# Staging the split K operand through a DRAM bounce buffer before it is stacked in SBUF, with the waits that go with it

A Trainium2 kernel in raw Bass, reviewed for correctness before it was run.

## The reference

~~~python
import numpy as np
import jax
import jax.numpy as jnp
def _softmax(x, axis=-1):
    return jax.nn.softmax(x, axis=axis)
def _gelu(x):
    return jax.nn.gelu(x, approximate=True)
def _silu(x):
    return jax.nn.silu(x)
def _sigmoid(x):
    return jax.nn.sigmoid(x)
def _layernorm(x, axis=-1, eps=1e-05):
    m = jnp.mean(x, axis=axis, keepdims=True)
    v = jnp.var(x, axis=axis, keepdims=True)
    return (x - m) / jnp.sqrt(v + eps)
def _scatter_add(tgt, idx, src, axis=0):
    return tgt.at[idx].add(src)
def _segment_sum(src, seg, n):
    return jax.ops.segment_sum(src, seg, n)
kernel_name = 'mk_flamingo_gated_d1_seqx_r4_c88f54'
def setup_inputs(seed: int=0):
    np.random.seed(seed)
    _w = jnp.asarray
    def _rec_inputs():
        import jax
        import jax.numpy as jnp
        _rk = jax.random.key(seed)
        x = -0.0005207 + 1.001 * jax.random.normal(jax.random.fold_in(_rk, 1), (32, 112, 256), jnp.float32)
        _lenS = 112 - jax.random.randint(jax.random.fold_in(_rk, 7), (32,), 0, max(1, 112 // 4) + 1, jnp.int32)
        _lenS2 = 375 - jax.random.randint(jax.random.fold_in(_rk, 8), (32,), 0, max(1, 375 // 4) + 1, jnp.int32)
        _ctx_1024P = jax.random.normal(jax.random.fold_in(_rk, 11), (32, 16, 256), jnp.float32)
        _ctx_1024c = jax.random.dirichlet(jax.random.fold_in(_rk, 511), 0.3 * jnp.ones((16,), jnp.float32), (32, 375))
        _ctx_1024t = jnp.einsum('bsk,bkd->bsd', _ctx_1024c, _ctx_1024P)
        _ctx_1024t = _ctx_1024t * jax.lax.rsqrt(jnp.mean(jnp.square(_ctx_1024t)) + 1e-12) * 0.953939
        ctx_1024 = -0.000514642 + 1.00011 * (_ctx_1024t + 0.3 * jax.random.normal(jax.random.fold_in(_rk, 611), (32, 375, 256), jnp.float32))
        _g = jax.random.normal(jax.random.fold_in(_rk, 9001), (2, 1), jnp.float32)
        _g = jnp.sign(_g) * jnp.maximum(jnp.abs(_g), 1.0) + (_g == 0) * 1.0
        g_xattn = _g[0]
        g_ffn = _g[1]
        return (x, ctx_1024, g_xattn, g_ffn)
    x, ctx_1024, g_xattn, g_ffn = _rec_inputs()
    def _L0_xattn_setup():
        import jax, jax.numpy as jnp
        import numpy as np
        import math
        B, S, D, H = (1, 512, 256, 16)
        DK = D // H
        DH = 64
        LOG_T_MIN = math.log(0.1)
        LOG_T_MAX = math.log(10.0)
        def _linear(x, W, b):
            return x @ W.T + b
        key = jax.random.key(seed)
        ks = jax.random.split(key, 20)
        p = 0.02
        return {'query': jax.random.normal(ks[0], (B, S, D), jnp.float32), 'key': jax.random.normal(ks[1], (B, S, D), jnp.float32), 'value': jax.random.normal(ks[2], (B, S, D), jnp.float32), 'Wq': jax.random.normal(ks[3], (D, D), jnp.float32) * p, 'bq': jax.random.normal(ks[4], (D,), jnp.float32) * p, 'Wk': jax.random.normal(ks[5], (D, D), jnp.float32) * p, 'bk': jax.random.normal(ks[6], (D,), jnp.float32) * p, 'Wv': jax.random.normal(ks[7], (D, D), jnp.float32) * p, 'bv': jax.random.normal(ks[8], (D,), jnp.float32) * p, 'Wo': jax.random.normal(ks[9], (D, D), jnp.float32) * p, 'bo': jax.random.normal(ks[10], (D,), jnp.float32) * p, 'w1': jax.random.normal(ks[11], (DH, 3), jnp.float32) * 0.3, 'b1': jax.random.normal(ks[12], (DH,), jnp.float32) * 0.1, 'w2': jax.random.normal(ks[13], (DH, DH), jnp.float32) * 0.1, 'b2': jax.random.normal(ks[14], (DH,), jnp.float32) * 0.1, 'w3': jax.random.normal(ks[15], (1, DH), jnp.float32) * 0.1, 'b3': jnp.full((1,), (LOG_T_MIN + LOG_T_MAX) / 2, jnp.float32)}
    _L0_xattn_all = _L0_xattn_setup()
    _L0_xattn_in = {k: v for k, v in _L0_xattn_all.items() if k in ('Wq', 'bq', 'Wk', 'bk', 'Wv', 'bv', 'Wo', 'bo', 'w1', 'b1', 'w2', 'b2', 'w3', 'b3')}
    del _L0_xattn_all
    def _L0_ffn_setup():
        import jax, jax.numpy as jnp
        import numpy as np
        HIDDEN = 256
        INNER = 1024
        def _weight_quant(w):
            scale = 1.0 / jnp.clip(jnp.mean(jnp.abs(w)), 1e-05)
            wq = jnp.clip(jnp.round(w * scale), -1.0, 1.0) / scale
            return w + jax.lax.stop_gradient(wq - w)
        def _act_quant(x):
            scale = 127.0 / jnp.clip(jnp.max(jnp.abs(x), axis=-1, keepdims=True), 1e-05)
            xq = jnp.clip(jnp.round(x * scale), -128.0, 127.0) / scale
            return x + jax.lax.stop_gradient(xq - x)
        def _bitlinear(x, w):
            return jnp.einsum('bsi,oi->bso', _act_quant(x), _weight_quant(w))
        key = jax.random.key(seed)
        k0, k1, k2, k3 = jax.random.split(key, 4)
        x = jax.random.normal(k0, (4, 512, HIDDEN), dtype=jnp.float32)
        w_gate = jax.random.normal(k1, (INNER, HIDDEN), dtype=jnp.float32) / np.sqrt(HIDDEN)
        w_up = jax.random.normal(k2, (INNER, HIDDEN), dtype=jnp.float32) / np.sqrt(HIDDEN)
        w_down = jax.random.normal(k3, (HIDDEN, INNER), dtype=jnp.float32) / np.sqrt(INNER)
        return {'x': x, 'w_gate': w_gate, 'w_up': w_up, 'w_down': w_down}
    _L0_ffn_all = _L0_ffn_setup()
    _L0_ffn_in = {k: v for k, v in _L0_ffn_all.items() if k in ('w_gate', 'w_up', 'w_down')}
    del _L0_ffn_all
    return {'x': x, 'ctx_1024': ctx_1024, 'g_xattn': g_xattn, 'g_ffn': g_ffn, 'L0_xattn_Wq': _L0_xattn_in['Wq'], 'L0_xattn_bq': _L0_xattn_in['bq'], 'L0_xattn_Wk': _L0_xattn_in['Wk'], 'L0_xattn_bk': _L0_xattn_in['bk'], 'L0_xattn_Wv': _L0_xattn_in['Wv'], 'L0_xattn_bv': _L0_xattn_in['bv'], 'L0_xattn_Wo': _L0_xattn_in['Wo'], 'L0_xattn_bo': _L0_xattn_in['bo'], 'L0_xattn_w1': _L0_xattn_in['w1'], 'L0_xattn_b1': _L0_xattn_in['b1'], 'L0_xattn_w2': _L0_xattn_in['w2'], 'L0_xattn_b2': _L0_xattn_in['b2'], 'L0_xattn_w3': _L0_xattn_in['w3'], 'L0_xattn_b3': _L0_xattn_in['b3'], 'L0_ffn_w_gate': _L0_ffn_in['w_gate'], 'L0_ffn_w_up': _L0_ffn_in['w_up'], 'L0_ffn_w_down': _L0_ffn_in['w_down']}
def reference(x, ctx_1024, g_xattn, g_ffn, L0_xattn_Wq, L0_xattn_bq, L0_xattn_Wk, L0_xattn_bk, L0_xattn_Wv, L0_xattn_bv, L0_xattn_Wo, L0_xattn_bo, L0_xattn_w1, L0_xattn_b1, L0_xattn_w2, L0_xattn_b2, L0_xattn_w3, L0_xattn_b3, L0_ffn_w_gate, L0_ffn_w_up, L0_ffn_w_down):
    import jax
    import jax.numpy as jnp
    def _L0_xattn_ref(query, key, value, Wq, bq, Wk, bk, Wv, bv, Wo, bo, w1, b1, w2, b2, w3, b3):
        import jax, jax.numpy as jnp
        import numpy as np
        import math
        B, S, D, H = (1, 512, 256, 16)
        DK = D // H
        DH = 64
        LOG_T_MIN = math.log(0.1)
        LOG_T_MAX = math.log(10.0)
        def _linear(x, W, b):
            return x @ W.T + b
        b, sq, d = query.shape
        sk = key.shape[1]
        h, dk = (H, DK)
        Q = _linear(query, Wq, bq).reshape(b, sq, h, dk).transpose(0, 2, 1, 3)
        K = _linear(key, Wk, bk).reshape(b, sk, h, dk).transpose(0, 2, 1, 3)
        V = _linear(value, Wv, bv).reshape(b, sk, h, dk).transpose(0, 2, 1, 3)
        qk = jnp.einsum('bhqd,bhkd->bhqk', Q, K)
        scores = qk / math.sqrt(dk)
        mean_sim = scores.mean(axis=(-2, -1))
        max_sim = scores.max(axis=-1).mean(axis=-1)
        probs = jax.nn.softmax(scores, axis=-1)
        entropy_proxy = jnp.var(probs, axis=-1, ddof=1).mean(axis=-1)
        feats = jnp.stack([mean_sim, max_sim, entropy_proxy], axis=-1)
        hidden = jax.nn.gelu(_linear(feats, w1, b1), approximate=False)
        hidden = jax.nn.gelu(_linear(hidden, w2, b2), approximate=False)
        log_t = jnp.clip(_linear(hidden, w3, b3), LOG_T_MIN, LOG_T_MAX)
        t = jnp.exp(log_t)[..., None]
        attn_scores = qk / (2.0 * t)
        attn = jax.nn.softmax(attn_scores, axis=-1)
        attn = jnp.nan_to_num(attn, nan=0.0)
        out = jnp.einsum('bhqk,bhkd->bhqd', attn, V)
        out = out.transpose(0, 2, 1, 3).reshape(b, sq, d)
        return _linear(out, Wo, bo)
    def _L0_ffn_ref(x, w_gate, w_up, w_down):
        import jax, jax.numpy as jnp
        import numpy as np
        HIDDEN = 256
        INNER = 1024
        def _weight_quant(w):
            scale = 1.0 / jnp.clip(jnp.mean(jnp.abs(w)), 1e-05)
            wq = jnp.clip(jnp.round(w * scale), -1.0, 1.0) / scale
            return w + jax.lax.stop_gradient(wq - w)
        def _act_quant(x):
            scale = 127.0 / jnp.clip(jnp.max(jnp.abs(x), axis=-1, keepdims=True), 1e-05)
            xq = jnp.clip(jnp.round(x * scale), -128.0, 127.0) / scale
            return x + jax.lax.stop_gradient(xq - x)
        def _bitlinear(x, w):
            return jnp.einsum('bsi,oi->bso', _act_quant(x), _weight_quant(w))
        gate = jax.nn.silu(_bitlinear(x, w_gate))
        up = _bitlinear(x, w_up)
        return _bitlinear(gate * up, w_down)
    x = x + jnp.tanh(g_xattn[0]) * _L0_xattn_ref(_layernorm(x, axis=-1), ctx_1024, ctx_1024, L0_xattn_Wq, L0_xattn_bq, L0_xattn_Wk, L0_xattn_bk, L0_xattn_Wv, L0_xattn_bv, L0_xattn_Wo, L0_xattn_bo, L0_xattn_w1, L0_xattn_b1, L0_xattn_w2, L0_xattn_b2, L0_xattn_w3, L0_xattn_b3)
    x = x + jnp.tanh(g_ffn[0]) * _L0_ffn_ref(_layernorm(x, axis=-1), L0_ffn_w_gate, L0_ffn_w_up, L0_ffn_w_down)
    return x
_drawn_inputs = setup_inputs
def setup_inputs(seed=0):
    import zlib
    import numpy as np
    out = dict(_drawn_inputs(seed))
    spreads = {}
    factors = {'L0_xattn_Wq': 8.0,
     'L0_xattn_bq': 8.0,
     'L0_xattn_Wk': 8.0,
     'L0_xattn_bk': 8.0,
     'L0_xattn_bv': 8.0,
     'L0_xattn_bo': 3.462,
     'L0_xattn_w1': 8.0,
     'L0_xattn_b1': 8.0,
     'L0_xattn_w2': 8.0,
     'L0_xattn_b2': 8.0,
     'L0_xattn_w3': 8.0}
    for name, (base, spread) in spreads.items():
        noise = np.random.default_rng([zlib.crc32(name.encode()), seed]).standard_normal(out[name].shape)
        drawn = base * np.exp(spread * noise) if base else spread * noise
        out[name] = jnp.asarray(drawn.astype(out[name].dtype))
    for name, factor in factors.items():
        out[name] = (out[name] * factor).astype(out[name].dtype)
    return out
~~~

## The kernel before

This version passed the check below.

Parts that the change does not touch are left out, as marked.

~~~python
import math
from contextlib import ExitStack
import concourse.bass as bass
from concourse import mybir
F32 = mybir.dt.float32
BF16 = mybir.dt.bfloat16
ALU = mybir.AluOpType
ACT = mybir.ActivationFunctionType
AX = mybir.AxisListType
B, SQ, SK, D = 32, 112, 375, 256
H, DK = 16, 16
P = 128
C = D // P
HG = P // DK
KC = 3
KR = SK // KC
VW = 32
F = 1024
FC = F // P
DH = 64
LOG_T_MIN, LOG_T_MAX = math.log(0.1), math.log(10.0)
EPS = 1e-5
ROUND = 1.5 * 2.0 ** 23
FLT_MAX = 3.4028234663852886e38
PARTS = 3
K_STACK = [0, 1, 2, 0, 1, 0]
STACK = len(K_STACK) * DK
MROW = STACK
SLOTS = 8
RING = 4
BACK = 20
LOOP_FROM = 6
TURNS = (B - 2 - LOOP_FROM) // RING
def attention(nc, cst, x_d, ctx_d, qbounce, res, st2):
    es = ExitStack()
    with es:
        def sb(name, shape, dt=F32):
            return es.enter_context(nc.sbuf_tensor(name, shape, dt))
        def ps(name, shape, dt=F32):
            return es.enter_context(nc.psum_tensor(name, shape, dt))
        def sem(name):
            return es.enter_context(nc.semaphore(name))
        wq, wk, wv, wo = (sb(f"w{n}_sb", [P, C, D]) for n in "qkvo")
        bq, bk = sb("bq_sb", [P, C]), sb("bk_sb", [P, C])
        bv, bo = sb("bv_sb", [P, D]), sb("bo_sb", [P, D])
        w1b = sb("w1b_sb", [P, 3, DH])
        w2t, w3b = sb("w2t_sb", [DH, DH]), sb("w3b_sb", [DH, P])
        b1, b2, b3 = sb("b1_sb", [DH, 1]), sb("b2_sb", [DH, 1]), sb("b3_sb", [P, 1])
        gx, tg = sb("gx_sb", [P, 1]), sb("tg_sb", [P, 1])
        ident, identb = sb("ident_sb", [P, P]), sb("identb_sb", [P, P], BF16)
        hmask = sb("hmask_sb", [P, HG])
        tgbo = sb("tgbo", [P, D])
        st1, mv = sb("st1", [SQ, B, 6]), sb("mv", [SQ, B, 2])
        rstd, vpe, sdev = sb("rstd", [SQ, B]), sb("vpe", [SQ, B]), sb("sdev", [SQ, B])
        ctxt = sb("ctxt", [P, RING, C, SK])
        xn, xnt = sb("xn", [SQ, D]), sb("xnt", [P, C, SQ])
        kp, qp = sb("kp", [P, 2, C, PARTS, SK], BF16), sb("qp", [P, 2, PARTS, C, SQ], BF16)
        r1k, r1q = sb("r1k", [P, C, SK]), sb("r1q", [P, C, SQ])
        kst = [sb(f"kst{i}", [MROW + PARTS, H, SK], BF16) for i in range(RING)]
        qst = [sb(f"qst{i}", [MROW + PARTS, H, SQ], BF16) for i in range(RING)]
        va = [sb(f"va{i}", [KR, KC, H, VW]) for i in range(RING)]
        sumk, sumq = sb("sumk", [P, RING, C]), sb("sumq", [P, RING, C])
        nm = sb("nm", [SQ, RING, H])
        nmp, nmr, nmt = sb("nmp", [SQ, PARTS, H], BF16), sb("nmr", [SQ, H]), sb("nmt", [PARTS * H, SQ], BF16)
        ex = sb("ex", [SQ, 4, SK])
        stats = sb("stats", [SQ, RING, H, 6])
        fa, fb, fc, fd = (sb(f"f{i}", [SQ, 2 * H]) for i in "abcd")
        prod, prodm = sb("prod", [P, 2, C]), sb("prodm", [P, 2, HG, C])
        hid1, hid2 = sb("hid1", [DH, 2 * H]), sb("hid2", [DH, 2 * H])
        lt, lt1, lt2 = (sb(x, [P, 2 * H]) for x in ("lt", "lt1", "lt2"))
        ct = sb("ct", [P, RING, H])
        pt = sb("pt", [KR, 8, KC, SQ])
        oa = sb("oa", [P, H // 4, SQ])
        rl, on, onn, ong = sb("rl", [SQ, H]), sb("on", [SQ, D]), sb("onn", [SQ, D]), sb("ong", [SQ, D])
        ot, xb = sb("ot", [P, C, SQ]), sb("xb", [SQ, D])
        p_s = [ps(f"p_s{i}", [P, 2, 512]) for i in range(2)]
        p_t = [ps(f"p_t{i}", [P, 512]) for i in range(2)]
        RIDE, RIDE_M = KC * SQ, (KC + 1) * SQ
        p_o = ps("p_o", [P, H // 4, SQ])
        p_m = ps("p_m", [P, 512])
        s_gate = sem("s_gate")
        s_w, s_x, s_k = sem("s_weights"), sem("s_x_loaded"), sem("s_consts")
        s_ctx = [sem(f"s_ctx{i}") for i in range(RING)]
        s_pre = sem("s_setup_dve")
        s_prp, s_pra = sem("s_setup_pool"), sem("s_setup_act")
        s_xn, s_xt, s_xtc = sem("s_xn"), sem("s_xt"), sem("s_xt_copied")
        s_kmm, s_kp0, s_kr1, s_kp1, s_kp2 = (sem(f"s_k_{i}") for i in ("projected", "part0", "rest1", "part1", "part2"))
        s_qmm, s_qp0, s_qr1, s_qp1, s_qp2 = (sem(f"s_q_{i}") for i in ("projected", "part0", "rest1", "part1", "part2"))
        s_vmm, s_vc = sem("s_v_projected"), sem("s_v_copied")
        s_kst = [sem(f"s_kstack{i}") for i in range(RING)]
        s_qst = [sem(f"s_qstack{i}") for i in range(RING)]
        s_qd = sem("s_q_in_dram")
        s_s, s_max, s_e1, s_bn = sem("s_scores"), sem("s_max"), sem("s_exp1"), sem("s_bn")
        s_mp, s_mpx, s_mt, s_mtc, s_mrow = sem("s_m_split"), sem("s_m_chain"), sem("s_m_transposed"), sem("s_m_copied"), sem("s_m_rows")
        s_feat, s_fx = sem("s_feats"), sem("s_feat_chain")
        s_h1, s_g1, s_h2, s_g2, s_h3, s_lt, s_ltx, s_c = (sem(f"s_mlp_{i}") for i in ("h1", "g1", "h2", "g2", "h3", "logt", "clip", "c"))
        s_st, s_e2, s_pv, s_oc = sem("s_scores_t"), sem("s_exp2"), sem("s_pv"), sem("s_o_copied")
        s_ob, s_rl, s_on, s_onx, s_ong = (sem(f"s_o_{i}") for i in ("back", "recip", "normed", "guard_chain", "guarded"))
        s_ott, s_otc, s_op, s_xb, s_x2 = sem("s_ot"), sem("s_ot_copied"), sem("s_o_projected"), sem("s_xb"), sem("s_x2")
        WEIGHTS = 15
        TGBO = 3
        def count(per_batch, n_s, j, extra=0):
            return per_batch * n_s + extra + (RING * per_batch) * j
        def ring_count(per_use, n_s, j, ring=RING):
            return per_use * (n_s // ring + 1) + (RING // ring * per_use) * j
        def pair_count(n_s, j):
            return n_s // 2 + 2 * j
        def held(engine, value):
            return value if isinstance(value, int) else engine.snap(value)
        ORDER = [(0, "K0"), (1, "K1"), (2, "OP"), (3, "H2"), (3, "Q"), (4, "V0"), (5, "V1"), (6, "OB")]
        RIDERS = {0: ["OT"], 1: ["XT", "MT"], 2: ["H1"], 3: ["H3"]}
        def active(piece, n):
            if piece in ("V0", "V1"):
                return 0 <= n < B
            if piece in ("XT", "K0", "K1", "Q"):
                return 0 <= n + 1 < B
# ... lines 117 to 155 left out
        def _(sp):
            sp.dma_start(res[:, :, :], x_d.rearrange("b s d -> s b d")).then_inc(s_x, 16)
            for i in range(2):
                sp.dma_start(ctxt[:, i], ctx_d[i].rearrange("(c p) k -> p c k", p=P)).then_inc(s_ctx[i], 16)
            for dst, name in ((wq, "wqt"), (wk, "wkt"), (wv, "wvt"), (wo, "wot")):
                sp.dma_start(dst[:, :, :], cst[name].rearrange("(c p) o -> p c o", p=P)).then_inc(s_w, 16)
            for dst, name in ((bq, "bq"), (bk, "bk"), (bv, "bv"), (bo, "bo"), (w2t, "w2t"), (w3b, "w3b"),
                              (b1, "b1"), (b2, "b2"), (b3, "b3"), (gx, "gx")):
                sp.dma_start(dst[:, :], cst[name]).then_inc(s_w, 16)
            sp.dma_start(w1b[:, :, :], cst["w1b"]).then_inc(s_w, 16)
            sp.dma_start(ident[:, :], cst["ident"]).then_inc(s_k, 16)
            sp.dma_start(hmask[:, :], cst["hmask"]).then_inc(s_k, 16)
            def slot(t, j):
                n, p = divmod(t, SLOTS)
                f = n + 1
                if p == 0 and n >= 0 and n + 2 < B:
                    src = ctx_d[held(sp, n + 2 + RING * j)]
                    if n >= 2:
                        sp.wait_ge(s_vmm, count(2, n - 2, j, 2))
                    sp.dma_start(ctxt[:, (n + 2) % RING], src.rearrange("(c p) k -> p c k", p=P)).then_inc(s_ctx[(n + 2) % RING], 16)
                if p == 1 and 0 <= n - 1 < B:
                    b = n - 1
                    sp.wait_ge(s_mtc, count(1, b, j, 1))
                    sp.dma_start(qst[b % RING][MROW:MROW + PARTS], nmt[:, :]).then_inc(s_mrow, 16)
                if p == 4 and f < B:
                    if f >= RING:
                        sp.wait_ge(s_st, count(2 * SLOTS, f - RING, j, 2 * SLOTS))
                        sp.sem_inc(s_gate, 1)
                    sp.wait_ge(s_kp2, count(2, f, j, 2))
                    for i, part in enumerate(K_STACK):
                        for c in range(C):
                            dst = kst[f % RING][i * DK:(i + 1) * DK].rearrange("d (h c) k -> d h c k", c=C)[:, :, c, :]
                            sp.dma_start(dst, kp[:, f % 2, c, part, :]).then_inc(s_kst[f % RING], 16)
                    sp.wait_ge(s_qp2, count(1, f, j, 1))
                    sp.dma_start(qbounce[f % RING].rearrange("r (p c) q -> p r (c q)", c=C),
                                 qp[:, f % 2].rearrange("p r c q -> p r (c q)")).then_inc(s_qd, 16)
                    sp.wait_ge(s_qd, count(16, f, j, 16))
                    for row, first in ((0, 0), (3, 1), (5, 2)):
                        src = qbounce[f % RING][first:PARTS].rearrange("r (d h) q -> (r d) (h q)", d=DK)
                        dst = qst[f % RING][row * DK:(row + PARTS - first) * DK].rearrange("p h q -> p (h q)")
                        sp.dma_start(dst, src).then_inc(s_qst[f % RING], 16)
            timeline(sp, slot)
        @block.gpsimd
        def _(pool):
            for i in range(RING):
                nc.gpsimd.memset(va[i][:, :, :, DK:VW], 1.0).then_inc(s_prp, 1)
                pool.wait_ge(s_prp, 2 * i + 1)
                nc.gpsimd.memset(kst[i][MROW:MROW + PARTS, :, :], 1.0).then_inc(s_prp, 1)
                pool.wait_ge(s_prp, 2 * i + 2)
            def slot(t, j):
                n, p = divmod(t, SLOTS)
                f, m = n + 1, n - 3
                if p == 0 and 0 <= n - 1 < B:
                    b = n - 1
                    src = nm[:, b % RING, :]
                    pool.wait_ge(s_max, count(SLOTS, b, j, SLOTS))
                    if b > 0:
                        pool.wait_ge(s_mt, count(1, b, j))
                    pool.sem_inc(s_gate, 1)
                    nc.gpsimd.tensor_scalar(nmp[:, 0], src, 1.0, 0.0, ALU.mult, ALU.add).then_inc(s_mpx, 1)
                    pool.wait_ge(s_mpx, count(3, b, j, 1))
                    nc.gpsimd.tensor_tensor(nmr[:, :], src, nmp[:, 0], ALU.subtract).then_inc(s_mpx, 1)
                    pool.wait_ge(s_mpx, count(3, b, j, 2))
                    pool.sem_inc(s_gate, 1)
                    nc.gpsimd.tensor_scalar(nmp[:, 1], nmr[:, :], 1.0, 0.0, ALU.mult, ALU.add).then_inc(s_mpx, 1)
                    pool.wait_ge(s_mpx, count(3, b, j, 3))
                    nc.gpsimd.tensor_tensor(nmp[:, 2], nmr[:, :], nmp[:, 1], ALU.subtract).then_inc(s_mp, 1)
                if p in (0, 1) and f < B:
                    c = p
                    pool.wait_ge(s_kr1, count(2, f, j, c + 1))
                    pool.sem_inc(s_gate, 1)
                    nc.gpsimd.tensor_scalar(kp[:, f % 2, c, 1], r1k[:, c], 1.0, 0.0, ALU.mult, ALU.add).then_inc(s_kp1, 1)
                    pool.wait_ge(s_kp1, count(2, f, j, c + 1))
                    nc.gpsimd.tensor_tensor(kp[:, f % 2, c, 2], r1k[:, c], kp[:, f % 2, c, 1], ALU.subtract).then_inc(s_kp2, 1)
                if p == 3 and f < B:
                    pool.wait_ge(s_qr1, count(2, f, j, 2))
                    pool.sem_inc(s_gate, 1)
                    nc.gpsimd.tensor_scalar(qp[:, f % 2, 1], r1q[:, :, :], 1.0, 0.0, ALU.mult, ALU.add).then_inc(s_qp1, 1)
                    pool.wait_ge(s_qp1, count(1, f, j, 1))
                    nc.gpsimd.tensor_tensor(qp[:, f % 2, 0], r1q[:, :, :], qp[:, f % 2, 1], ALU.subtract).then_inc(s_qp2, 1)
                if p == 6 and 0 <= m < B:
                    if m == 0:
                        pool.wait_ge(s_x, 16)
                        pool.wait_ge(s_pre, TGBO)
                    if m > 0:
                        pool.wait_ge(s_x2, count(1, m, j))
                    nc.gpsimd.tensor_tensor(xb[:, :], res[:, m + RING * j, :], tgbo[0:SQ, :], ALU.add).then_inc(s_xb, 1)
                    pool.wait_ge(s_on, count(1, m, j, 1))
                    pool.sem_inc(s_gate, 1)
                    nc.gpsimd.tensor_scalar(onn[:, :], on[:, :], 0.0, -FLT_MAX, ALU.min, ALU.max).then_inc(s_onx, 1)
                    nc.gpsimd.tensor_scalar(on[:, :], on[:, :], FLT_MAX, 0.0, ALU.min, ALU.max).then_inc(s_onx, 1)
# ... lines 247 to 252 left out
        def _(dve):
# ... lines 254 to 265 left out
            chain(nc.vector.tensor_copy(identb[:, :], ident[:, :]))
            for i, s in enumerate((1.0 / (SQ * SK), -1.0 / SQ, 1.0 / (SQ * (SK - 1.0) * (SK // 2) ** 2))):
                chain(nc.vector.tensor_scalar(w1b[:, i], w1b[:, i], s, None, ALU.mult))
            dve.wait_ge(s_x, 16)
            for b in range(B):
                last = nc.vector.bn_stats(st1[:, b], res[:, b, :])
            chain(last)
            for b in range(B):
# ... lines 274 to 277 left out
            chain(nc.vector.reciprocal(rstd[:, :], sdev[:, :]))
            odd, even = float(SK // 2), float(SK - SK // 2)
            def slot(t, j):
                n, p = divmod(t, SLOTS)
                f, m, m4 = n + 1, n - 3, n - 4
                if p == 0 and f < B:
                    if f > 0:
                        dve.wait_ge(s_xt, count(1, f, j))
                    nc.vector.tensor_scalar(xn[:, :], res[:, f + RING * j, :], mv[:, f + RING * j, 0:1], rstd[:, bass.ds(f + RING * j, 1)],
                                            ALU.subtract, ALU.mult).then_inc(s_xn, 1)
                if p == 4 and n % 2 == 0 and 2 <= n <= B:
# ... lines 289 to 300 left out
                if 0 <= t < SLOTS * B:
                    dve.wait_ge(s_s, count(SLOTS, n, j, p + 1))
                    nc.vector.tensor_reduce(nm[:, n % RING, 2 * p:2 * p + 2], p_s[t % 2][0:SQ, :, 0:SK], axis=AX.X, op=ALU.max,
                                            negate=True).then_inc(s_max, 1)
                if p in (0, 1) and f < B:
                    c = p
                    dve.wait_ge(s_kp0, count(2, f, j, c + 1))
                    if f > 0:
                        dve.wait_ge(s_kp2, count(2, f - 1, j, c + 1))
                    nc.vector.scalar_tensor_tensor(out=r1k[:, c], in0=p_m[:, 0:SK], scalar=bk[:, c:c + 1], in1=kp[:, f % 2, c, 0],
                                                   op0=ALU.add, op1=ALU.subtract).then_inc(s_kr1, 1)
                if p == 1 and n % 2 == 0 and 2 <= n <= B:
# ... lines 313 to 326 left out
                    upto(2)
                    nc.vector.scalar_tensor_tensor(out=fb[:, :], in0=fb[:, :], scalar=even * odd / SK, in1=fb[:, :], op0=ALU.mult, op1=ALU.mult).then_inc(s_fx, 1)
                    upto(4)
                    nc.vector.tensor_tensor(prodm[:, :, :, :], prod[:, :, :].unsqueeze(2).to_broadcast([P, 2, HG, C]),
# ... lines 331 to 338 left out
                if p == 2 and 0 <= m4 < B:
                    dve.wait_ge(s_op, count(1, m4, j, 1))
                    dve.wait_ge(s_xb, count(1, m4, j, 1))
                    nc.vector.scalar_tensor_tensor(out=res[:, m4 + RING * j, :], in0=p_m[0:SQ, 0:D], scalar=tg[0:SQ, 0:1], in1=xb[:, :],
                                                   op0=ALU.mult, op1=ALU.add).then_inc(s_x2, 1)
                if p == 3 and 0 <= m4 < B:
                    dve.wait_ge(s_x2, count(1, m4, j, 1))
                    nc.vector.bn_stats(st2[:, m4 + RING * j, :], res[:, m4 + RING * j, :])
                if p == 3 and f < B:
                    dve.wait_ge(s_qp0, count(2, f, j, 2))
                    if f > 0:
                        dve.wait_ge(s_qp2, count(1, f, j))
                    for c in range(C):
                        nc.vector.scalar_tensor_tensor(out=r1q[:, c], in0=p_m[:, c * SQ:(c + 1) * SQ], scalar=bq[:, c:c + 1], in1=qp[:, f % 2, 2, c],
                                                       op0=ALU.add, op1=ALU.subtract).then_inc(s_qr1, 1)
                if p in (4, 5) and 0 <= n < B:
# ... lines 355 to 359 left out
                    for ch in ((0, 1) if p == 4 else (2,)):
                        last = nc.vector.tensor_tensor(va[n % RING][:, ch, :, 0:DK],
                                                       p_m[0:KR, (ch % 2) * D:(ch % 2 + 1) * D].rearrange("k (h d) -> k h d", d=DK),
                                                       bv[0:KR, :].rearrange("k (h d) -> k h d", d=DK), ALU.add)
                    last.then_inc(s_vc, 1)
                if p == 6 and 0 <= m < B:
                    ob = p_m[0:SQ, 0:H * VW].rearrange("q (h v) -> q h v", v=VW)
                    dve.wait_ge(s_ob, count(1, m, j, 1))
                    nc.vector.reciprocal(rl[:, :], ob[:, :, DK]).then_inc(s_rl, 1)
                    dve.wait_ge(s_rl, count(1, m, j, 1))
                    if m > 0:
                        dve.wait_ge(s_ong, count(1, m, j))
                    nc.vector.tensor_tensor(on[:, :].rearrange("q (h d) -> q h d", d=DK), ob[:, :, 0:DK],
                                            rl[:, :].unsqueeze(2).to_broadcast([SQ, H, DK]), ALU.mult).then_inc(s_on, 1)
            timeline(dve, slot)
        @block.scalar
        def _(act):
# ... lines 377 to 380 left out
            def slot(t, j):
# ... lines 382 to 391 left out
                if p == 2 and 0 <= n - 1 < B:
                    b = n - 1
                    act.wait_ge(s_mt, count(1, b, j, 1))
                    if b > 0:
                        act.wait_ge(s_mrow, count(16, b, j))
                    nc.scalar.copy(nmt[:, :], p_t[0].ap().bitcast(BF16)[0:PARTS * H, 2 * RIDE_M:2 * RIDE_M + SQ]).then_inc(s_mtc, 1)
                if p == 2 and f < B:
                    act.wait_ge(s_xt, count(1, f, j, 1))
# ... lines 400 to 409 left out
                if 0 <= t - 1 < SLOTS * B:
# ... lines 411 to 414 left out
                    for i in range(2):
                        h = 2 * pe_ + i
                        last = nc.scalar.activation(ex[:, 2 * ((t - 1) % 2) + i, :], p_s[(t - 1) % 2][0:SQ, i, 0:SK], ACT.Exp,
                                                    bias=nm[:, ne % RING, h:h + 1])
                    last.then_inc(s_e1, 1)
# ... lines 420 to 423 left out
                        act.wait_ge(s_pv, count(4, nr, j, pr // 2 - 1))
                    for i in range(2):
                        h = 2 * pr + i
                        act.wait_ge(s_st, count(2 * SLOTS, nr, j, h + 1))
                        if h == 0 and nr % 2 == 0:
                            act.wait_ge(s_c, nr // 2 + 1 + 2 * j)
                        nc.scalar.activation(pt[:, (2 * r + i) % 8], p_t[i][0:KR, 0:RIDE].rearrange("k (c q) -> k c q", c=KC), ACT.Exp,
                                             scale=ct[0:KR, nr % RING, h:h + 1]).then_inc(s_e2, 1)
                if p == 2 and pair:
                    act.wait_ge(s_h1, pair_count(n, j))
                    if n > 2:
                        act.wait_ge(s_h2, pair_count(n, j) - 1)
                    nc.scalar.activation(hid1[:, :], p_t[0][0:DH, RIDE:RIDE + 2 * H], ACT.Gelu, bias=b1[:, 0:1]).then_inc(s_g1, 1)
                if p == 3 and pair:
                    act.wait_ge(s_h3, pair_count(n, j))
                    nc.scalar.activation(lt[:, :], p_t[0][:, RIDE:RIDE + 2 * H], ACT.Identity, bias=b3[:, 0:1]).then_inc(s_lt, 1)
                if p == 4 and pair:
                    act.wait_ge(s_ltx, 3 * (n // 2) + 6 * j)
                    r0 = (n - 2) % RING
                    nc.scalar.activation(ct[:, r0:r0 + 2].rearrange("p b h -> p (b h)"), lt2[:, :], ACT.Exp, scale=-1.0).then_inc(s_c, 1)
                if p in (0, 1) and f < B:
                    c = p
                    act.wait_ge(s_kmm, count(2, f, j, c + 1))
                    if f >= 2 and c == 0:
                        act.wait_ge(s_kst[(f - 2) % RING], ring_count(192, f - 2, j))
                    nc.scalar.activation(kp[:, f % 2, c, 0], p_m[:, 0:SK], ACT.Identity, bias=bk[:, c:c + 1],
                                         accum_out=sumk[:, f % RING, c:c + 1]).then_inc(s_kp0, 1)
                if p == 3 and f < B:
                    act.wait_ge(s_qmm, count(1, f, j, 1))
                    if f >= 2:
                        act.wait_ge(s_qd, count(16, f - 2, j, 16))
                    for c in range(C):
                        nc.scalar.activation(qp[:, f % 2, 2, c], p_m[:, c * SQ:(c + 1) * SQ], ACT.Identity, bias=bq[:, c:c + 1],
                                             accum_out=sumq[:, f % RING, c:c + 1]).then_inc(s_qp0, 1)
                if p == 5 and 0 <= m < B:
                    act.wait_ge(s_pv, count(4, m, j, 4))
                    if m > 0:
                        act.wait_ge(s_ob, count(1, m, j))
                    nc.scalar.copy(oa[:, :, :], p_o[:, :, :]).then_inc(s_oc, 1)
            timeline(act, slot)
        @block.tensor
        def _(pe):
            pe.wait_ge(s_pre, 11)
            def take(piece, n, j):
                free = before(piece, n, j)
                if free is not None:
                    pe.wait_ge(*free)
            def slot(t, j):
                n, p = divmod(t, SLOTS)
                f, m, m4 = n + 1, n - 3, n - 4
                mm = nc.tensor.matmul
                if p == 3 and active("H2", n):
                    take("H2", n, j)
                    pe.wait_ge(s_g1, pair_count(n, j))
                    pe.sem_inc(s_gate, 1)
                    mm(p_m[0:DH, 0:2 * H], w2t[:, :], hid1[:, :], start=True, stop=True).then_inc(s_h2, 1)
                if 0 <= t < SLOTS * B:
                    if p == 0:
                        pe.wait_ge(s_kst[n % RING], ring_count(192, n, j))
                        pe.wait_ge(s_qst[n % RING], ring_count(48, n, j))
                    if t >= 2:
                        pe.wait_ge(s_e1, count(SLOTS, n, j, p - 1))
                    for i in range(2):
                        h = 2 * p + i
                        last = mm(p_s[t % 2][0:SQ, i, 0:SK], qst[n % RING][0:STACK, h, :], kst[n % RING][0:STACK, h, :], start=True, stop=True)
                    last.then_inc(s_s, 1)
                if p in (0, 1) and f < B:
                    c = p
                    take(f"K{c}", n, j)
                    if c == 0:
                        pe.wait_ge(s_ctx[f % RING], ring_count(16, f, j))
                    for k in range(C):
                        last = mm(p_m[:, 0:SK], wk[:, k, c * P:(c + 1) * P], ctxt[:, f % RING, k, :], start=(k == 0), stop=(k == C - 1))
                    last.then_inc(s_kmm, 1)
                if p == 2 and active("OP", n):
                    take("OP", n, j)
                    pe.wait_ge(s_otc, count(1, m4, j, 1))
                    for k in range(C):
                        last = mm(p_m[0:SQ, 0:D], ot[:, k, :], wo[:, k, :], start=(k == 0), stop=(k == C - 1))
                    last.then_inc(s_op, 1)
                if p == 3 and f < B:
                    take("Q", n, j)
                    pe.wait_ge(s_xtc, count(1, f, j, 1))
# ... lines 507 to 527 left out
                if 0 <= r < SLOTS * B:
# ... lines 529 to 533 left out
                    for i in range(2):
# ... lines 535 to 537 left out
                        for c in range(KC):
                            last = mm(p_t[i][0:KR, c * SQ:(c + 1) * SQ], kst[nr % RING][:, h, c * KR:(c + 1) * KR], qst[nr % RING][:, h, :], start=True, stop=True)
                        last.then_inc(s_st, 1)
                if SLOTS * B <= r < SLOTS * B + SLOTS and p < 4:
# ... lines 542 to 552 left out
                if p == 1 and active("MT", n):
                    pe.wait_ge(s_mp, count(1, n - 1, j, 1))
                    pe.sem_inc(s_gate, 1)
                    nc.tensor.transpose(p_t[0].ap().bitcast(BF16)[0:PARTS * H, 2 * RIDE_M:2 * RIDE_M + SQ], nmp[:, :, :].rearrange("q r h -> q (r h)"),
                                        identb[0:SQ, 0:SQ]).then_inc(s_mt, 1)
                if p == 2 and active("H1", n):
# ... lines 559 to 582 left out
def ffn(nc, cst, res, st2, out_d):
    es = ExitStack()
    with es:
        def sb(name, shape, dt=F32):
            return es.enter_context(nc.sbuf_tensor(name, shape, dt))
        def ps(name, shape, dt=F32):
            return es.enter_context(nc.psum_tensor(name, shape, dt))
        def sem(name):
            return es.enter_context(nc.semaphore(name))
        WC = D * F // P
        HF = F // 2
# ... lines 594 to 616 left out
        p_y = [ps(f"p_y{i}", [P, 512]) for i in range(2)]
        s_w = [sem(f"s_f_{i}") for i in ("gate_weights", "up_weights", "down_weights")]
        s_c, s_pre, s_pra, s_prp, s_tot = (sem(f"s_f_{i}") for i in ("constants", "setup_dve", "setup_act", "setup_pool", "wtotals"))
        s_xn, s_xmx, s_xsc, s_xinv, s_xr, s_xq, s_xt, s_xtc = (sem(f"s_f_{i}") for i in (
# ... lines 621 to 626 left out
        XN, XMAX, XROUND, XT, GU, SILU, MUL, HROUND, HT, HTC, DOWN, OUT = 5, 4, 3, 2, 1, 1, 0, -1, -2, -2, -2, -3
        FIRST, LAST = -XN, B - OUT
        FROM = 5
# ... lines 630 to 639 left out
        @block.sync
        def _(sp):
            for i, name in enumerate(("wgt", "wut", "wdt")):
                sp.dma_start(wraw[i][:, :], cst[name].rearrange("(c p) o -> p c o", p=P)).then_inc(s_w[i], 16)
            sp.dma_start(ident[:, :], cst["ident"]).then_inc(s_c, 16)
            sp.dma_start(gf[:, :], cst["gf"]).then_inc(s_c, 16)
            def slot(s, o):
                n = s + OUT
                if 0 <= n < B:
                    out = out_d[n + o]
                    sp.wait_ge(s_yo, n + 1 + o)
                    sp.dma_start(out, yo[n % 2][:, :]).then_inc(s_out[n % 2], 16)
            timeline(sp, slot)
            for i in range(2):
                sp.wait_ge(s_out[i], 16 * (B // 2))
        @block.gpsimd
        def _(pool):
            nc.gpsimd.memset(ones[:, :], 1.0).then_inc(s_prp, 1)
        @block.vector
        def _(dve):
# ... lines 660 to 685 left out
            def slot(s, o):
# ... lines 687 to 734 left out
                if 0 <= n < B:
# ... lines 736 to 738 left out
                    nc.vector.scalar_tensor_tensor(out=yo[n % 2][:, :], in0=p_y[n % 2][0:SQ, 0:D], scalar=ysc[:, bass.ds(n + o, 1)],
                                                   in1=res[:, n + o, :], op0=ALU.mult, op1=ALU.add).then_inc(s_yo, 1)
            timeline(dve, slot)
        @block.scalar
        def _(act):
# ... lines 744 to 750 left out
            def slot(s, o):
                n = s + XROUND
                if 0 <= n < B:
                    act.wait_ge(s_xinv, n + 1 + o)
                    if n >= 2:
                        act.wait_ge(s_xq, n - 1 + o)
                    act.sem_inc(s_gate, 1)
                    nc.scalar.activation(xr[n % 2][:, :], xn[n % 2][:, :], ACT.Copy, scale=xinv[:, bass.ds(n + o, 1)], bias=ROUND).then_inc(s_xr, 1)
                n = s + XN
                if 0 <= n < B:
                    if n >= 2:
                        act.wait_ge(s_xr, n - 1 + o)
                    act.sem_inc(s_gate, 1)
                    nc.scalar.activation(xn[n % 2][:, :], res[:, n + o, :], ACT.Identity, scale=rstd[:, bass.ds(n + o, 1)],
                                         bias=nmr[:, bass.ds(n + o, 1)]).then_inc(s_xn, 1)
                n = s + HROUND
                if 0 <= n < B:
                    act.wait_ge(s_hinv, n + 1 + o)
                    if n >= 2:
                        act.wait_ge(s_hq, n - 1 + o)
                    act.sem_inc(s_gate, 1)
                    nc.scalar.activation(hr[n % 2][:, :], hh[n % 2][:, :], ACT.Copy, scale=hinv[:, bass.ds(n + o, 1)], bias=ROUND).then_inc(s_hr, 1)
                n = s + HTC
# ... lines 774 to 785 left out
                if 0 <= n < B:
                    for hf in range(2):
                        act.wait_ge(s_g, 2 * n + hf + 1 + 2 * o)
                        if n >= 2 and hf == 0:
                            act.wait_ge(s_h, 2 * n - 2 + 2 * o)
                        act.sem_inc(s_gate, 1)
                        nc.scalar.activation(sg[n % 2][:, hf * HF:(hf + 1) * HF], p_g[hf][0:SQ, :], ACT.Silu, scale=gus[:, n + o, 0:1]).then_inc(s_sg, 1)
            timeline(act, slot)
        @block.tensor
        def _(pe):
# ... lines 796 to 798 left out
            pe.wait_ge(s_pre, 9)
            def product(dst, wm, lhs, hf):
                for k in range(C):
                    last = nc.tensor.matmul(dst[0:SQ, :], lhs[:, k, :], wq8[wm][:, k * F + hf * HF:k * F + (hf + 1) * HF],
                                            start=(k == 0), stop=(k == C - 1))
                return last
# ... lines 805 to 822 left out
                if 0 <= n < B:
                    pe.wait_ge(s_xtc, n + 1 + o)
                    if n == 0:
                        pe.wait_ge(s_pre, 13)
                    for hf in range(2):
                        if n > 0:
                            pe.wait_ge(s_sg, 2 * n + hf - 1 + 2 * o)
                        product(p_g[hf], 0, xqt[n % 2], hf).then_inc(s_g, 1)
                    for hf in range(2):
                        if n > 0:
                            pe.wait_ge(s_h, 2 * n + hf - 1 + 2 * o)
                        product(p_u[hf], 1, xqt[n % 2], hf).then_inc(s_u, 1)
                n = s + DOWN
                if 0 <= n < B:
                    pe.wait_ge(s_htc, n + 1 + o)
                    if n == 0:
                        pe.wait_ge(s_pre, 15)
                    if n >= 2:
                        pe.wait_ge(s_yo, n - 1 + o)
                    for k in range(FC):
                        last = nc.tensor.matmul(p_y[n % 2][0:SQ, 0:D], hqt[n % 2][:, k, :], wq8[2][:, k * D:(k + 1) * D], start=(k == 0), stop=(k == FC - 1))
                    last.then_inc(s_y, 1)
            timeline(pe, slot)
def gated_block(nc, x_d, ctx_d, cst, out_d):
    qbounce = nc.dram_tensor("qbounce", (RING, PARTS, DK * H, SQ), BF16).ap()
    with nc.sbuf_tensor("res", [SQ, B, D], F32) as res, nc.sbuf_tensor("st2", [SQ, B, 6], F32) as st2:
        attention(nc, cst, x_d, ctx_d, qbounce, res, st2)
        ffn(nc, cst, res, st2, out_d)
def kernel(x, ctx_1024, g_xattn, g_ffn, L0_xattn_Wq, L0_xattn_bq, L0_xattn_Wk, L0_xattn_bk, L0_xattn_Wv, L0_xattn_bv,
           L0_xattn_Wo, L0_xattn_bo, L0_xattn_w1, L0_xattn_b1, L0_xattn_w2, L0_xattn_b2, L0_xattn_w3, L0_xattn_b3,
           L0_ffn_w_gate, L0_ffn_w_up, L0_ffn_w_down):
    import numpy as np
    import concourse.bacc as bacc
    from concourse.bass_utils import run_bass_kernel_spmd as run
    def rows(a, n=P):
        a = np.asarray(a).reshape(-1)
        return np.broadcast_to(a, (n, a.size))
    def by_tile(w):
        w = np.asarray(w)
        return w.reshape(HG, C, DK, -1).transpose(1, 2, 0, 3).reshape(D, -1)
    arrays = {
        "x": x, "ctxt": np.asarray(ctx_1024).transpose(0, 2, 1),
        "wqt": by_tile(L0_xattn_Wq).T, "wkt": by_tile(L0_xattn_Wk).T,
        "bq": by_tile(L0_xattn_bq).reshape(C, P).T, "bk": by_tile(L0_xattn_bk).reshape(C, P).T,
        "wvt": np.asarray(L0_xattn_Wv).T, "wot": np.asarray(L0_xattn_Wo).T,
        "bv": rows(L0_xattn_bv), "bo": rows(L0_xattn_bo),
        "w1b": np.broadcast_to(np.asarray(L0_xattn_w1).T, (P, 3, DH)), "b1": np.asarray(L0_xattn_b1).reshape(DH, 1),
        "w2t": np.asarray(L0_xattn_w2).T, "b2": np.asarray(L0_xattn_b2).reshape(DH, 1),
        "w3b": np.broadcast_to(np.asarray(L0_xattn_w3).reshape(DH, 1), (DH, P)), "b3": rows(L0_xattn_b3),
        "gx": rows(g_xattn), "gf": rows(g_ffn),
        "wgt": np.asarray(L0_ffn_w_gate).T, "wut": np.asarray(L0_ffn_w_up).T, "wdt": np.asarray(L0_ffn_w_down).T,
        "ident": np.eye(P, dtype=np.float32), "hmask": np.tile(np.eye(HG, dtype=np.float32), (DK, 1)),
# ... lines 875 to 877 left out
    aps = {k[:-5]: nc.dram_tensor(k, a.shape, mybir.dt.from_np(a.dtype), kind="ExternalInput").ap() for k, a in arrays.items()}
    out = nc.dram_tensor("out_dram", (B, SQ, D), F32, kind="ExternalOutput").ap()
# ... lines 880 to 882 left out
~~~

## The change

The K parts of each batch are no longer stacked by twelve SBUF-to-SBUF DMAs. Two DMAs per batch write them to a new DRAM ring `kbounce` as soon as each half of the channels is split, and three wide contiguous DMAs then fill the stacked rows of `kst`, as Q already does through `qbounce`. The new semaphore `s_kd` counts the writes into DRAM, so `kp` can be released earlier. The Q bounce write moves ahead of the wait for the old stack, so that it overlaps with that wait.

~~~diff
--- before.py
+++ after.py
@@ -30,9 +30,9 @@
 RING = 4
 BACK = 20
 LOOP_FROM = 6
 TURNS = (B - 2 - LOOP_FROM) // RING
-def attention(nc, cst, x_d, ctx_d, qbounce, res, st2):
+def attention(nc, cst, x_d, ctx_d, kbounce, qbounce, res, st2):
     es = ExitStack()
     with es:
         def sb(name, shape, dt=F32):
             return es.enter_context(nc.sbuf_tensor(name, shape, dt))
@@ -88,9 +88,9 @@
         s_qmm, s_qp0, s_qr1, s_qp1, s_qp2 = (sem(f"s_q_{i}") for i in ("projected", "part0", "rest1", "part1", "part2"))
         s_vmm, s_vc = sem("s_v_projected"), sem("s_v_copied")
         s_kst = [sem(f"s_kstack{i}") for i in range(RING)]
         s_qst = [sem(f"s_qstack{i}") for i in range(RING)]
-        s_qd = sem("s_q_in_dram")
+        s_kd, s_qd = sem("s_k_in_dram"), sem("s_q_in_dram")
         s_s, s_max, s_e1, s_bn = sem("s_scores"), sem("s_max"), sem("s_exp1"), sem("s_bn")
         s_mp, s_mpx, s_mt, s_mtc, s_mrow = sem("s_m_split"), sem("s_m_chain"), sem("s_m_transposed"), sem("s_m_copied"), sem("s_m_rows")
         s_feat, s_fx = sem("s_feats"), sem("s_feat_chain")
         s_h1, s_g1, s_h2, s_g2, s_h3, s_lt, s_ltx, s_c = (sem(f"s_mlp_{i}") for i in ("h1", "g1", "h2", "g2", "h3", "logt", "clip", "c"))
@@ -176,20 +176,28 @@
                 if p == 1 and 0 <= n - 1 < B:
                     b = n - 1
                     sp.wait_ge(s_mtc, count(1, b, j, 1))
                     sp.dma_start(qst[b % RING][MROW:MROW + PARTS], nmt[:, :]).then_inc(s_mrow, 16)
+                if p in (2, 3) and f < B:
+                    c = p - 2
+                    if f >= RING and c == 0:
+                        sp.wait_ge(s_kst[f % RING], ring_count(48, f - RING, j))
+                        sp.sem_inc(s_gate, 1)
+                    sp.wait_ge(s_kp2, count(2, f, j, c + 1))
+                    dst = kbounce[f % RING].rearrange("r (p c) k -> p c r k", c=C)[:, c]
+                    sp.dma_start(dst, kp[:, f % 2, c]).then_inc(s_kd, 16)
                 if p == 4 and f < B:
+                    sp.wait_ge(s_qp2, count(1, f, j, 1))
+                    sp.dma_start(qbounce[f % RING].rearrange("r (p c) q -> p r (c q)", c=C),
+                                 qp[:, f % 2].rearrange("p r c q -> p r (c q)")).then_inc(s_qd, 16)
                     if f >= RING:
                         sp.wait_ge(s_st, count(2 * SLOTS, f - RING, j, 2 * SLOTS))
                         sp.sem_inc(s_gate, 1)
-                    sp.wait_ge(s_kp2, count(2, f, j, 2))
-                    for i, part in enumerate(K_STACK):
-                        for c in range(C):
-                            dst = kst[f % RING][i * DK:(i + 1) * DK].rearrange("d (h c) k -> d h c k", c=C)[:, :, c, :]
-                            sp.dma_start(dst, kp[:, f % 2, c, part, :]).then_inc(s_kst[f % RING], 16)
-                    sp.wait_ge(s_qp2, count(1, f, j, 1))
-                    sp.dma_start(qbounce[f % RING].rearrange("r (p c) q -> p r (c q)", c=C),
-                                 qp[:, f % 2].rearrange("p r c q -> p r (c q)")).then_inc(s_qd, 16)
+                    sp.wait_ge(s_kd, count(32, f, j, 32))
+                    for row, last in ((0, 2), (3, 1), (5, 0)):
+                        src = kbounce[f % RING][0:last + 1].rearrange("r (d h) k -> (r d) (h k)", d=DK)
+                        dst = kst[f % RING][row * DK:(row + last + 1) * DK].rearrange("p h k -> p (h k)")
+                        sp.dma_start(dst, src).then_inc(s_kst[f % RING], 16)
                     sp.wait_ge(s_qd, count(16, f, j, 16))
                     for row, first in ((0, 0), (3, 1), (5, 2)):
                         src = qbounce[f % RING][first:PARTS].rearrange("r (d h) q -> (r d) (h q)", d=DK)
                         dst = qst[f % RING][row * DK:(row + PARTS - first) * DK].rearrange("p h q -> p (h q)")
@@ -444,9 +452,9 @@
                 if p in (0, 1) and f < B:
                     c = p
                     act.wait_ge(s_kmm, count(2, f, j, c + 1))
                     if f >= 2 and c == 0:
-                        act.wait_ge(s_kst[(f - 2) % RING], ring_count(192, f - 2, j))
+                        act.wait_ge(s_kd, count(32, f - 2, j, 32))
                     nc.scalar.activation(kp[:, f % 2, c, 0], p_m[:, 0:SK], ACT.Identity, bias=bk[:, c:c + 1],
                                          accum_out=sumk[:, f % RING, c:c + 1]).then_inc(s_kp0, 1)
                 if p == 3 and f < B:
                     act.wait_ge(s_qmm, count(1, f, j, 1))
@@ -478,9 +486,9 @@
                     pe.sem_inc(s_gate, 1)
                     mm(p_m[0:DH, 0:2 * H], w2t[:, :], hid1[:, :], start=True, stop=True).then_inc(s_h2, 1)
                 if 0 <= t < SLOTS * B:
                     if p == 0:
-                        pe.wait_ge(s_kst[n % RING], ring_count(192, n, j))
+                        pe.wait_ge(s_kst[n % RING], ring_count(48, n, j))
                         pe.wait_ge(s_qst[n % RING], ring_count(48, n, j))
                     if t >= 2:
                         pe.wait_ge(s_e1, count(SLOTS, n, j, p - 1))
                     for i in range(2):
@@ -843,11 +851,12 @@
                         last = nc.tensor.matmul(p_y[n % 2][0:SQ, 0:D], hqt[n % 2][:, k, :], wq8[2][:, k * D:(k + 1) * D], start=(k == 0), stop=(k == FC - 1))
                     last.then_inc(s_y, 1)
             timeline(pe, slot)
 def gated_block(nc, x_d, ctx_d, cst, out_d):
+    kbounce = nc.dram_tensor("kbounce", (RING, PARTS, DK * H, SK), BF16).ap()
     qbounce = nc.dram_tensor("qbounce", (RING, PARTS, DK * H, SQ), BF16).ap()
     with nc.sbuf_tensor("res", [SQ, B, D], F32) as res, nc.sbuf_tensor("st2", [SQ, B, 6], F32) as st2:
-        attention(nc, cst, x_d, ctx_d, qbounce, res, st2)
+        attention(nc, cst, x_d, ctx_d, kbounce, qbounce, res, st2)
         ffn(nc, cst, res, st2, out_d)
 def kernel(x, ctx_1024, g_xattn, g_ffn, L0_xattn_Wq, L0_xattn_bq, L0_xattn_Wk, L0_xattn_bk, L0_xattn_Wv, L0_xattn_bv,
            L0_xattn_Wo, L0_xattn_bo, L0_xattn_w1, L0_xattn_b1, L0_xattn_w2, L0_xattn_b2, L0_xattn_w3, L0_xattn_b3,
            L0_ffn_w_gate, L0_ffn_w_up, L0_ffn_w_down):
~~~

## The check

The check is the build for the chip, then a run in the instruction-level simulator with its race detector on. The run must end, and the outputs must be finite and agree with the reference within bounds. The ways it can end:

A. it passes
B. a data race: two accesses to the same memory (SBUF, PSUM or DRAM) that nothing orders, a PSUM bank conflict among them
C. a semaphore race: a wait that different increments can meet, or an increment or clear that is not ordered with a wait and can change what the wait sees
D. deadlock or hang: instructions wait on each other for ever, whether the build finds the cycle, the simulator stops, or the run times out
E. NaN or inf turns up in an output or on the way
F. wrong values: finite, but they differ from the reference by more than the check allows
G. a read of memory that was never written or still holds another tile's data, or an access out of bounds
H. the build refuses the kernel: no space, an operand or instruction that the hardware rules do not allow, or a check of the builder such as low-precision accumulation
I. the chip stops the program with an error

## The review, before the run

**Layout.** `by_tile` puts head `hg*C + c`, depth `d` at partition `d*HG + hg` of tile `c`. The write view `"r (p c) k -> p c r k"` puts it in DRAM row `p*2 + c = d*16 + (hg*2 + c)`, which is `d*H + h`. The read view `"r (d h) k -> (r d) (h k)"` returns row `d` of part `r` with heads in order. The old `"d (h c) k -> d h c k"` gave the same placement.

The `(r d)` merge is legal, since the stride of `r` is 16 times that of `d`.

**Stack order.** The pairs (0,2), (3,1), (5,0) copy parts 0,1,2, then 0,1, then 0 into row groups 0–2, 3–4 and 5. That is `K_STACK = [0, 1, 2, 0, 1, 0]`. Rows 0 to 95 are all written. Rows 96 to 98 stay with the memset of ones.

**`kp` to `kbounce`.** The write for half `c` waits on `s_kp2` at `2f + c + 1`. Pool makes that increment after part 1 (`s_kp1`) and after `s_kr1`. DVE makes `s_kr1` after `s_kp0` from ScalarE. All three parts are therefore ordered before the DMA reads them, and Pool's work on the other half touches other bytes.

**Reuse of `kp`.** ScalarE waits for `s_kd` at `32(f-2) + 32` before it overwrites buffer `f % 2`. Both DMAs of batch `f-2` have read by then. Pool's later writes follow ScalarE through `s_kp0` and `s_kr1`, so one wait at `c == 0` is enough.

**`s_kd` counts.** Each batch adds 2 × 16 = 32, and the loop step is 4 × 32 = 128 per `j`, which `count` supplies. The two DMAs may be in flight together, but SP waits for the full sum at p == 4 before it issues those of `f+1`. No partial increment of a later batch can meet an earlier wait. The total is 1024.

**`s_kst` counts.** Three DMAs give 48 per use. The PE wait is now `ring_count(48, n, j)`: 48 for batches 0–3, 96 for 4–7. The 192-count wait on ScalarE has been replaced.

**`kbounce` write after read.** Slot `f % 4` was last read by the stack DMAs of `f-4`. SP waits `s_kst[f % RING]` at `ring_count(48, f - RING, j)` before the first half, so those reads have landed. The second half follows on the same queue owner. The read back waits for both writes.

**`kst` reuse.** The `s_st` wait for `f-4` still stands before the kst and qst DMAs, and `s_st` comes after the first score pass on the same PE.

**`qbounce`, the place that deserves the least trust.** Its write now stands before the `s_st` wait that used to order it after the read by `qst` DMAs of `f-4`. Another chain must hold.

At p == 1 of the same slot group SP waits `s_mtc` for `b = n-1 = f-2`. ScalarE makes that increment after `s_mt`. The PE transpose behind `s_mt` runs at slot `n`, p == 1, after PE has waited `s_qst` for batches up to `n = f-1`.

For the first reuse, `f = 4`, SP waits `s_mtc >= 3`. PE had long since waited `s_qst[0] >= 48` at batch 0. The DRAM read of `f-4` therefore happens before the write. `qp` itself is still protected by `s_qd`.

**Deadlock.** The new SP waits on `s_kp2` at p == 2 and 3 need only K work from slots p == 0 and 1 of the same group. That work needs the ctx load and `s_kd` of `f-2`, both from earlier SP instructions. For `s_st` of `f-4`, with the lag `BACK = 20`, PE reaches the last tile at `t = 8f - 5`, before the scores of `f` that need the new stack. Moving `s_qp2` forward adds no cycle, as those scores need both stacks anyway.

**Build.** The DRAM views mirror those of `qbounce`. The stack row is 12,000 bytes, and the write has 384 runs of 750 bytes, far below the descriptor limit. SBUF use does not change, and one semaphore is added.

**Numerics.** The same bf16 bytes are copied, so results should not change.

Chances: A 91%, B 4%, C 1%, D 1%, E 0.5%, F 1%, G 0.5%, H 1%, I 0%.

Forecast: A

## The result

The version passed the check.

## Which parts matter

Each of these was run through the same check:

- the change without its part at lines 180 to 181 (from `if p == 4 and f < B:`) of the kernel before: deadlocked ("DeadlockException: Deadlock detected! / simulate(): machine quiescent with 13 timeline(s) still parked — deadlock: /   core 0 I-2194: parked on DeviceAcquire { device: Engine { engine: Activation, component: WAIT_STAGE }, role: OTHER, parts: DeviceParts { mask: 65535, mode: 0 } }")
- the change without its part at lines 184 to 191 (from `sp.wait_ge(s_kp2, count(2, f, j, 2))`) of the kernel before: failed with a semaphore race ("SemaphoreRace: PE (I-3886) waits for semaphore $126 s_kstack0 >= 48, which can be met by SP (I-79) (incremented it to 16), SP (I-80) (incremented it to 32), SP (I-81) (incremented it to 48) and also by SP (I-83) (incremented it to 80), SP (I-84) (incremented it to 96), SP (I-85) (incremented it to 112): on hardware the wait may pass after either.")

## Why

**Both halves must change together.** The rewrite moves the source of K's stack from `kp` to `kbounce`. The new writes raise `s_kd`. The new reads wait for it and raise `s_kst` by less than before. Each of the two runs with a part left out shows what happens when one half is missing.

**The writes.** Without the part at lines 180 to 181 (the insertions around `if p == 4 and f < B:`) the run deadlocked. For f = 0, SP's own increments of `s_kd` at p == 2 and 3 stand ahead of its wait `sp.wait_ge(s_kd, count(32, f, j, 32))` at p == 4. With those increments gone, nothing else raises `s_kd`, so the stack DMAs are never issued. That part also holds the early Q write, so `s_qd` loses its increments too, but SP stops at the `s_kd` wait first. PE, at p == 0 of n = 0, then waits on `s_kst[0]` for increments that never come. The tool names the Activation engine as parked. It does not say on which semaphore.

**The counts.** Without the part at lines 184 to 191 the twelve old DMAs stay, at 16 each, or 192 per use, and the old Q write stays beside the new one. PE's wait is now `ring_count(48, n, j)`, which is 48 for n = 0. The tool reports that `s_kstack0 >= 48` can be met by I-79 to I-81 and also by I-83 to I-85. In the version that passed, three DMAs give 3 × 16 = 48, so PE's wait needs all of them.

**`s_kd`.** Two DMAs per batch share it, and both may be in flight. Every wait asks for the full 32 of a batch. SP waits for that sum at p == 4 before it issues the next batch's writes, so no later increment fills an earlier count. A wait for 16, meant as half 0 only, could be met by increments of both halves (not run).

**`kp` is released earlier.** ScalarE waits `count(32, f - 2, j, 32)` before it overwrites buffer `f % 2`. Both DMAs that read it have completed by then. Pool's rewrites follow through `s_kp0` and `s_kr1`. Had the old 192-count wait on `s_kst` stayed, `s_kst[0]` would reach 192 only after four uses, that is after batch 12, while ScalarE needs it at f = 2. By reading, that is a hang (not run).

**`qbounce` is written earlier.** Its write no longer follows the `s_st` wait. SP's wait on `s_mtc` at p == 1 of n = f - 1 still covers it. That count comes from ScalarE after PE's transpose at p == 1 of the same n, and PE passed `s_qst` for batch f - 4 three batches earlier. A second chain runs through `s_qp2`. Pool raises it after `s_qr1`, and DVE makes that increment at p == 3 after its wait on `s_s` for the same slot, which again follows PE's `s_qst` waits.

**`kbounce` reuse.** SP waits `ring_count(48, f - RING, j)` directly. The `s_mtc` chain appears to give the same order, so this wait may be redundant (not run).

**Layout.** DRAM row `p*2 + c` equals `d*16 + h`, and the slices `[0:last + 1]` give parts 0,1,2, then 0,1, then 0, as `K_STACK` asks. Copying Q's `first:PARTS` would have given parts 1,2 and 2 in the later groups, and so wrong products (not run).

**Not settled.** The runs removed whole blocks. None tested the early Q write, the `kbounce` reuse wait or a single count on its own. The bodies of `timeline` and `before` are not shown.

## On a chip

No run on a chip is shown, so the gain in time from two wide writes and three reads in place of twelve copies is open. The order from write to read through DRAM rests on the full completion count of `s_kd` and `s_qd`, and the reuse of a DRAM slot on that of `s_kst` and `s_qst`. The Trainium skill's page "DMA: Bandwidth & Descriptors" gives that count as the ordering a kernel has, since DMAs on one queue do not order each other.

## The review in hindsight

The review was right, and the deciding step was the one on `qbounce`: "Another chain must hold." It saw that moving the write took away its old order. It then named the replacement through `s_mtc`, `s_mt` and PE's `s_qst` wait, with f = 4 worked out. Its count of `s_kst`, "Three DMAs give 48 per use", is the match that the second partial run breaks.

Two small points could be added. Resting the reuse of `kbounce` on the explicit `s_kst` wait is sound; by reading, the chain built for `qbounce` appears to cover that buffer as well, since PE waits on `s_kst` and `s_qst` at the same place. The review also did not name the second chain for `qbounce`, through `s_qp2`, which SP waits for directly before the write.

## What to carry to other kernels

When the number of DMAs behind a semaphore changes, change every wait on it in the same edit: a wait left too small can be met by a subset of the DMAs, as the race detector reported in the second partial run. When a producer moves to a new semaphore, check that its increments are really in the code, since a wait with no producer hangs the machine. When a DMA moves ahead of a wait, find the chain that still orders it after the last reader of its destination. When two DMAs in flight share a semaphore, wait only for their full sum, and check that any later DMA on that semaphore is issued behind that sum or behind the wait, as SP's own wait at p == 4 puts the next batch's writes behind the sum here.
